# A change to a kernel

A Trainium2 kernel in raw Bass. Each change is traced through the code before it is run; then its result is given, and at the end why.

## The inputs

From the reference program:

~~~python
kernel_name = 'mk_xattn_seq_d2_seqx_r4_ddf4c1'
~~~

The reference program's inputs, by name, type and shape:

~~~text
x: float32 [4, 512, 256]
ctx_768: float32 [4, 1601, 192]
L0_xattn_Wq1: float32 [256, 1024]
L0_xattn_Wk1: float32 [256, 1024]
L0_xattn_Wv1: float32 [256, 1024]
L0_xattn_Wo1: float32 [1024, 256]
L0_xattn_bo1: float32 [256]
L0_xattn_Wq2: float32 [256, 1024]
L0_xattn_Wk2: float32 [192, 1024]
L0_xattn_Wv2: float32 [192, 1024]
L0_xattn_Wo2: float32 [1024, 256]
L0_xattn_bo2: float32 [256]
L0_xattn_Wp: float32 [256, 2048]
L0_xattn_bp: float32 [2048]
L0_xattn_Wf: float32 [1024, 256]
L0_xattn_bf: float32 [256]
L0_xattn_g1: float32 [256]
L0_xattn_b1: float32 [256]
L0_xattn_g2: float32 [256]
L0_xattn_b2: float32 [256]
L0_xattn_g3: float32 [256]
L0_xattn_b3: float32 [256]
L1_xattn_sq_w: float32 [256, 256]
L1_xattn_sk_w: float32 [256, 256]
L1_xattn_sv_w: float32 [256, 256]
L1_xattn_so_w: float32 [256, 256]
L1_xattn_so_b: float32 [256]
L1_xattn_cq_w: float32 [256, 256]
L1_xattn_ck_w: float32 [192, 256]
L1_xattn_cv_w: float32 [192, 256]
L1_xattn_co_w: float32 [256, 256]
L1_xattn_co_b: float32 [256]
L1_xattn_n1_g: float32 [256]
L1_xattn_n1_b: float32 [256]
L1_xattn_n2_g: float32 [256]
L1_xattn_n2_b: float32 [256]
L1_xattn_n3_g: float32 [256]
L1_xattn_n3_b: float32 [256]
L1_xattn_n4_g: float32 [256]
L1_xattn_n4_b: float32 [256]
L1_xattn_f1_w1: float32 [256, 1024]
L1_xattn_f1_b1: float32 [1024]
L1_xattn_f1_w2: float32 [1024, 256]
L1_xattn_f1_b2: float32 [256]
L1_xattn_f2_w1: float32 [256, 1024]
L1_xattn_f2_b1: float32 [1024]
L1_xattn_f2_w2: float32 [1024, 256]
L1_xattn_f2_b2: float32 [256]
~~~

## The kernel

This version passes the check below. Parts that the changes do not touch are left out, as marked.

~~~python
import math
from contextlib import ExitStack, suppress
from typing import Callable, NamedTuple
import concourse.bass as bass
from concourse import mybir
F32 = mybir.dt.float32
F32R = mybir.dt.float32r
ALU = mybir.AluOpType
ACT = mybir.ActivationFunctionType
AX = mybir.AxisListType
P = 128
B = 4
NQ = 512
DIM = 256
KT = DIM // P
# ... lines 16 to 21 left out
FF = 1024
FT = FF // P
# ... lines 24 to 26 left out
BANK = 512
class Attention:
    def __init__(self, name, layer, keys, cross):
        self.name, self.layer, self.keys, self.cross = name, layer, keys, cross
# ... lines 31 to 35 left out
        self.NG = B * self.groups_b
        self.kp = keys + keys % 2
        self.NC = -(-keys // P)
        self.NCP = -(-self.NC // 2)
        self.U = self.NCP * self.G
        self.scale = self.dh ** -0.5
# ... lines 42 to 45 left out
    def chunk_rows(self, c):
        return min(P, self.keys - c * P)
# ... lines 48 to 79 left out
def words(ap):
    return ap.bitcast(F32) if ap.dtype == F32R else ap
class Program:
# ... lines 83 to 89 stand in the diff
        self.q, self.k, self.v, self.o = {}, {}, {}, {}
        for a in (SELF0, CROSS0, SELF1, CROSS1):
            self.q[a.name] = [dram(f"q_{p}_{a.name}", [a.NG, a.rows, NQ], F32) for p in ("hi", "lo")]
            self.k[a.name] = [dram(f"k_{p}_{a.name}", [a.NG, a.rows, a.kp], F32) for p in ("hi", "lo")]
            self.v[a.name] = dram(f"v_{a.name}", [B, P, a.NC, a.groups_b * P], F32)
# ... lines 95 to 97 left out
        self.fill = dram("fill", [32, 2, CROSS1.kp], F32)
# ... lines 99 to 105 left out
    def sem(self, name):
        handle = self.phase_sems.enter_context(self.nc.semaphore(name))
        self.handles.append(handle)
        return handle
    def start_phase(self):
        self.old_sems.close()
        self.done_sems.close()
        self.old_sems, self.old_handles = self.phase_sems, self.handles
        self.phase_sems, self.handles = ExitStack(), []
    def join_phase(self):
        self.kept = self.phase_sems, self.handles
        self.phase_sems, self.handles = self.done_sems, []
    def end_join(self):
        self.done_handles = self.handles
# ... lines 120 to 129 left out
    def put(self, name, shape, dt, at):
        with ExitStack() as below:
            if at:
                below.enter_context(self.nc.sbuf_tensor(f"below_{name}", [P, at // 4], F32))
            return below.enter_context(self.nc.sbuf_tensor(name, shape, dt))
    def vcol(self, name, t):
        at = VEC_AT[name] + t
# ... lines 137 to 178 left out
def wide_projection(pr, name, block, attention, attn, x_in, after=None, x_out=None, fill=False):
# ... lines 180 to 184 left out
    cross = a.cross
# ... lines 186 to 188 left out
    VH = 2
    vw = a.inner // VH
    LAST = B - 1
    NX = 1 if after else 2
    NZ = 1 if after else 2
    ND, NA = 4, 4
    SPL, VPL = 6, 4
    OP = 2
    qs = [("q", m) for m in range(qt)]
    ks = [("k", m) for m in range(qt * len(kcols))]
    vs = [("v", m) for m in range(a.NC * VH)]
    kvs = sorted(ks + vs, key=lambda step: (step[1] + 0.5) / len(ks if step[0] == "k" else vs))
# ... lines 201 to 203 left out
    def of(b, steps):
        return [(kind, m, b) for kind, m in steps] if 0 <= b < B else []
    front = [("after", 0), ("after", 1), ("residual", 0)]
    mean, var_, scale, shift = ([(kind, 0)] for kind in ("mean", "var", "scale", "shift"))
    context = [("context", 0), ("context", 1)]
    def sem(what):
        return pr.sem(f"{name}_{what}")
    w_raw = [sem(f"w_raw{s}") for s in range(8)]
    w_hi, w_split = sem("w_hi"), sem("w_split")
    x_loaded, x_stored, x_summed = ([sem(f"{what}{n}") for n in range(NX)] for what in
# ... lines 214 to 218 left out
    centred, squared, inverted = sem("centred"), sem("squared"), sem("inverted")
    rooted, scaled = sem("rooted"), sem("scaled")
    z_hi_done, z_done, hi_done = sem("z_hi_done"), sem("z_done"), sem("hi_done")
    split_stored = [sem(f"split_stored{s}") for s in range(SPL)]
    v_stored = [sem(f"v_stored{s}") for s in range(VPL)]
# ... lines 224 to 229 left out
    with ExitStack() as st:
        def sb(what, shape, dt=F32):
# ... lines 232 to 318 left out
        else:
# ... lines 320 to 334 left out
            for b in range(B):
                now = qs + kvs
# ... lines 337 to 345 left out
        split_no = {step: n for n, step in enumerate(s for s in steps if s[0] in "qk")}
# ... lines 347 to 368 left out
        def product5(out, x_, xsl, y, ysl):
            pairs = [(x_[0][:, 0], y[0][:, 0]), (x_[0][:, 0], y[1][:, 0]), (x_[1][:, 0], y[0][:, 0]),
                     (x_[0][:, 1], y[0][:, 1])]
            rest = (x_[0], y[1]) if x_ is not c else (x_[1], y[0])
# ... lines 373 to 377 left out
        def _(sp):
# ... lines 379 to 407 left out
            for step in steps:
                kind, m, b = step
                if kind == "load_o":
                    part = slice(m * OP, (m + 1) * OP)
# ... lines 412 to 497 left out
        def _(pe):
# ... lines 499 to 506 left out
            for step in steps:
                kind, m, b = step
                if kind == "after" and b == 0:
                    if m:
                        continue
                    outs = [free_d(("after", t, b)) for t in range(KT)]
# ... lines 513 to 622 left out
        def _(dve):
            for step in steps:
# ... lines 625 to 641 left out
                        dve.wait_ge(d_tile, d_no["after", t, b] + 1)
                        nc.vector.scalar_tensor_tensor(out=xb[:, t, :], in0=d_bank(("after", t, b)),
                                                       scalar=pr.vcol(after[2], t), in1=x_from[:, t, :],
                                                       op0=ALU.add, op1=ALU.add).then_inc(x_summed[0], 1)
                    dve.wait_ge(x_summed[0], KT * (b + 1))
                    dve.sem_inc(d_read, KT)
                elif kind == "mean":
# ... lines 649 to 651 left out
                    for half in HALVES:
# ... lines 653 to 655 left out
                        last.then_inc(centred, 1)
                    dve.wait_ge(centred, 2 * b + 2)
# ... lines 658 to 676 left out
                elif kind == "shift":
                    for n, half in enumerate(HALVES):
                        dve.wait_ge(z_hi_done, 2 * b + n + 1)
# ... lines 680 to 688 left out
                elif kind in ("q", "k"):
                    n, w = split_no[step], NQ if kind == "q" else k_place(m)[2]
                    dve.wait_ge(hi_done, n + 1)
                    nc.vector.tensor_tensor(sp_lo[:, n % SPL, 0:w], d_bank(step)[:, 0:w],
                                            sp_hi[:, n % SPL, 0:w].bitcast(F32), ALU.subtract).then_inc(d_read, 1)
# ... lines 694 to 712 left out
def tile_bytes(shape):
    return 4 * math.prod(shape[1:])
def narrow_slots(a):
# ... lines 716 to 721 stand in the diff
    dead = (len(order) - 1) * slot
    late = dead + slot + tile_bytes([P, 4, 4, BANK])
    tail = late + 3 * 4 * tile_bytes([P, NQ]) + tile_bytes([P, NQ])
# ... lines 725 to 727 left out
def feed_phase(pr, name, after, ff, attn=None, x_in=None, x_out=None, before=None, block=None):
# ... lines 729 to 733 left out
    cross = a is not None and a.cross
# ... lines 735 to 738 left out
    NV = a.NC if attn else 0
    LAST = B - 1
    qs = [("q", m) for m in range(qt)]
    ks = [("k", m) for m in range(qt * len(kcols))]
    vs = [("v", ch) for ch in range(NV)]
# ... lines 744 to 746 left out
    def front(b):
        return [("after", 0, b), ("after", 1, b), ("residual", 0, b)] if b < B else []
    def norm(ln, b, part):
        return [(part, ln, b)] if 0 <= b < B else []
    def of(b, steps):
        return [(kind, m, b) for kind, m in steps] if 0 <= b < B else []
    def gates(b, m0, m1):
        return of(b, [("gate", m) for m in range(m0, m1)])
    kvs = sorted(ks + vs, key=lambda step: (step[1] + 0.5) / len(ks if step[0] == "k" else vs))
    outs = [("gate_end", 0), ("out", 0), ("out", 1), ("store_x", 0)]
    def window_plain(b):
        return (gates(b + 1, 0, 3) + front(b + 2) + gates(b + 1, 3, 4) + norm(0, b + 2, "mean")
                + gates(b + 1, 4, 6) + norm(0, b + 2, "var") + gates(b + 1, 6, FT) + of(b + 1, outs[:1])
                + norm(0, b + 2, "scale") + of(b + 1, outs[1:2]) + norm(0, b + 2, "shift") + of(b + 1, outs[2:]))
    def window_self(b):
        held = of(b - 1, qs + ks) if b == LAST else []
# ... lines 763 to 783 stand in the diff
    GR = 2 if geglu else 3
    SPL = 4 if cross else 3
    VPL = 8 if cross else 4
    NR = 16 if before else 8
    NO = 2 if before and not cross else 1
    EARLY = 0
    OP = 2
# ... lines 791 to 794 left out
    def o_next(b):
        return [e for e in range(b + 1, B) if o_at(e) == o_at(b)][:1]
    def sem(what):
        return pr.sem(f"{name}_{what}")
    w_hi, w_split = sem("w_hi"), sem("w_split")
    x_loaded, x_stored = sem("x_loaded"), sem("x_stored")
# ... lines 801 to 805 left out
    HALVES = [slice(0, NQ // 2), slice(NQ // 2, NQ)]
    x_summed, centred = sem("x_summed"), sem("centred")
    squared, inverted, rooted, scaled = sem("squared"), sem("inverted"), sem("rooted"), sem("scaled")
    z_hi_done, z_done = sem("z_hi_done"), sem("z_done")
# ... lines 810 to 816 stand in the diff
        def put(what, shape, dt, at):
            return pr.put(f"{name}_{what}", shape, dt, at)
        def sb(what, shape, dt=F32):
            if not before:
                return st.enter_context(nc.sbuf_tensor(f"{name}_{what}", shape, dt))
            if geglu:
                starts[what] = 1024 * WP_AT[what]
                return put(what, shape, dt, starts[what])
            region = region_of.get(what, "top")
            at = room_at[region]
            room_at[region] += tile_bytes(shape)
            assert room_at[region] <= room_ends[region], (name, what, region)
            starts[what] = at
# ... lines 830 to 866 left out
        if attn:
            sp_hi, sp_lo = sb("split_hi", [P, SPL, NQ], F32R), sb("split_lo", [P, SPL, NQ], F32R)
            v_sb = sb("v_sb", [P, VPL, a.groups_b * P])
            if cross:
# ... lines 871 to 874 left out
                if before:
                    ctx_raw = put("ctx_raw", [P, 2, SCP], F32, starts["c_lo"])
        if before and geglu:
            raw_rooms = put("w_raw", [P, 5, 1024], F32, starts["split_hi"])
        if before:
            with nc.psum_tensor(f"{name}_ps", [P, ND + NA, BANK], F32) as ps:
# ... lines 881 to 886 stand in the diff
        for which, hi, lo, p, t, n in weights:
            src = pr.ins[which].rearrange("(t p) n -> p t n", p=p)
            for_context = cross and which in attn[4:6]
            step = 1 if for_context else max(1, 1024 // n)
            for t0 in range(0, t, step):
                for n0 in range(0, n, 1024):
                    t1, n1 = min(t, t0 + step), min(n, n0 + 1024)
                    stacked = for_context and t0 == 1
                    pieces.append((src[:, t0:t1, n0:n1], hi[:, t0:t1, n0:n1], lo[:, t0:t1, n0:n1],
                                   p, t1 - t0, n1 - n0, stacked))
            split_by[which] = len(pieces)
        if before and geglu:
            EARLY = split_by[after[1]]
# ... lines 900 to 902 left out
        elif before:
            EARLY = split_by[attn[5]] if cross else len(pieces) - 1
# ... lines 905 to 948 left out
        split_no = {step: n for n, step in enumerate(s for s in steps if s[0] in "qk")}
        v_no = {step: n for n, step in enumerate(s for s in steps if s[0] == "v")}
        ln_no = {step[1:]: n for n, step in enumerate(s for s in steps if s[0] == "mean")}
# ... lines 952 to 962 left out
        def load_early(sp):
            for i in early:
                load_piece(sp, i)
            if cross:
                sp.dma_start(ctx_raw[:], pr.ins["ctx"][0]).then_inc(ctx_loaded, 16)
        def load_first(sp):
# ... lines 969 to 971 left out
            for n, loaded in enumerate(o_first):
                for h in range(2):
                    sp.dma_start(words(o[0][h][:, n * OP:(n + 1) * OP]), pr.o[after[0].name][h][n * OP:(n + 1) * OP]
                                 .rearrange("g p n -> p g n")).then_inc(loaded, 16)
# ... lines 976 to 1010 left out
        if before:
            n_early = split_by[ff[3]] if geglu else EARLY
            early, late = range(n_early), range(n_early, EARLY)
# ... lines 1014 to 1026 left out
        def product5(out, x_, xsl, y, ysl):
            pairs = [(x_[0][:, 0], y[0][:, 0]), (x_[0][:, 0], y[1][:, 0]), (x_[1][:, 0], y[0][:, 0]),
                     (x_[0][:, 1], y[0][:, 1])]
            rest = (x_[0], y[1]) if x_ is not c else (x_[1], y[0])
            pairs.append(tuple(t[:, 1] for t in rest))
# ... lines 1032 to 1037 stand in the diff
                sp.dma_start(x_from[:], x_in[b]).then_inc(x_loaded, 16)
            def load_context(b):
                sp.dma_start(ctx_raw[:], pr.ins["ctx"][b]).then_inc(ctx_loaded, 16)
            def store_split(step, scr, m, c0, w):
                n, b = split_no[step], step[2]
                sp.wait_ge(d_read, d_no[step] + 1)
                for part, src in zip(scr, (sp_hi, sp_lo)):
                    flat = part.rearrange("(b g) r s -> b (g r) s", b=B)
                    sp.dma_start(flat[b, m * P:(m + 1) * P, c0:c0 + w], words(src[:, n % SPL, 0:w]))\
                        .then_inc(split_stored[n % SPL], 16)
# ... lines 1048 to 1056 left out
            else:
                load_x(0)
                load_pieces(None, w_o)
                for n, loaded in enumerate(o_first):
                    for h in range(2):
                        sp.dma_start(words(o[0][h][:, n * OP:(n + 1) * OP]), pr.o[after[0].name][h][n * OP:(n + 1) * OP]
                                     .rearrange("g p n -> p g n")).then_inc(loaded, 16)
                load_pieces(w_o, w_last)
            for step in steps:
# ... lines 1066 to 1078 left out
                elif kind == "residual" and b < LAST:
                    sp.wait_ge(x_summed, KT * (b + 1))
# ... lines 1081 to 1085 left out
                elif kind == "store_x":
                    for t in ([slice(0, KT)] if b < LAST else [slice(t, t + 1) for t in range(KT)]):
                        sp.wait_ge(d_read, d_no["out", t.stop - 1, b] + 1)
                        sp.dma_start(x_out[b][:, t], x[b % 2][:, t]).then_inc(x_stored, 16)
                elif kind == "q":
                    store_split(step, pr.q[a.name], m, 0, NQ)
                elif kind == "k":
                    store_split(step, pr.k[a.name], *k_place(m))
                elif kind == "v":
                    sp.wait_ge(a_read, a_no[step] + 1)
# ... lines 1096 to 1103 stand in the diff
                    sp.wait_ge(v_stored[s], 16 * len(range(s, len(v_no), VPL)))
        @block.gpsimd
        def _(pool):
            if not before:
                pr.clear_old(pool)
            if attn:
# ... lines 1110 to 1112 left out
                nc.gpsimd.memset(pad[:, :, 16:32], 0.0).then_inc(pad_done, 1)
                pool.wait_ge(pad_done, 1)
                nc.gpsimd.memset(pad[:, :, 16:17], 1.0).then_inc(pad_done, 1)
            if before and attn:
                pool.wait_ge(o_loaded[o_at(LAST)], 32 * o_loads(LAST))
                pr.clear(pool, pr.done_handles)
        @block.tensor
        def _(pe):
# ... lines 1121 to 1134 left out
            for step in steps:
# ... lines 1136 to 1149 left out
                                last = nc.tensor.matmul(d_bank(("after", t, b)), wo[wi][:, kt, t * P:(t + 1) * P],
                                                        o[0][yi][:, kt], start=(kt + wi + yi == 0),
                                                        stop=(kt == ko - 1 and wi == 1))
# ... lines 1153 to 1159 left out
                elif kind == "mean":
                    if m:
                        pe.wait_ge(d_read, d_no["out", KT - 1, b] + 1)
                    else:
                        pe.wait_ge(x_summed, KT * (b + 1))
                    statistic(free_d(step), x[b % 2])
                elif kind == "var":
                    pe.wait_ge(squared, 2 * ln_no[m, b] + 2)
                    statistic(free_d(step), sq)
                elif kind == "gate":
                    if m == 0:
                        pe.wait_ge(w_split, split_by[w_1])
                        pe.wait_ge(z_done, ln_no[0, b] + 1)
# ... lines 1173 to 1214 left out
        def _(act):
# ... lines 1216 to 1223 left out
            for step in steps:
# ... lines 1225 to 1231 left out
                elif kind == "mean":
                    for n, half in enumerate(HALVES):
                        act.wait_ge(centred, 2 * ln_no[m, b] + n + 1)
                        nc.scalar.activation(sq[:, :, half], xc[:, :, half], ACT.Square).then_inc(squared, 1)
                elif kind == "scale":
                    for n, half in enumerate(HALVES):
                        act.wait_ge(inverted, 2 * ln_no[m, b] + n + 1)
                        nc.scalar.activation(var[:, half], var[:, half], ACT.Sqrt).then_inc(rooted, 1)
                elif kind == "shift":
                    if m == 0 and b:
                        act.wait_ge(a_tile, a_no["gate", FT - 1, b - 1] + 1)
                        if geglu:
                            act.wait_ge(d_tile, d_no["gate", FT - 1, b - 1] + 1)
                    elif m and b and cross:
                        act.wait_ge(d_tile, d_no["q", qt - 1, b - 1] + 1)
                    elif m and b:
                        act.wait_ge(d_tile, d_no["k", len(ks) - 1, b - 1] + 1)
                        act.wait_ge(a_tile, v_last[b - 1] + 1)
                    for n, half in enumerate(HALVES):
                        act.wait_ge(scaled, 2 * ln_no[m, b] + n + 1)
# ... lines 1252 to 1254 left out
                        last.then_inc(z_hi_done, 1)
                elif kind == "gate":
                    g = gate_no(b, m)
                    act.wait_ge(a_tile, a_no[step] + 1)
                    if g >= GR and geglu:
                        act.wait_ge(d_read, d_no["gate", (g - GR) % FT, (g - GR) // FT] + 1)
                    elif g >= GR:
                        act.wait_ge(u_lo, g - GR + 1)
                    nc.scalar.activation(gate[:, g % GR, :], a_bank(step), ACT.Gelu,
                                         bias=pr.vcol(ff[4], FT * geglu + m)).then_inc(a_read, 1)
                    if m:
# ... lines 1266 to 1271 stand in the diff
                elif kind in ("q", "k"):
                    n, w = split_no[step], NQ if kind == "q" else k_place(m)[2]
                    act.wait_ge(d_tile, d_no[step] + 1)
                    if n >= SPL:
                        act.wait_ge(split_stored[n % SPL], 32 * (n // SPL))
                    nc.scalar.copy(sp_hi[:, n % SPL, 0:w], d_bank(step)[:, 0:w]).then_inc(hi_done, 1)
                elif kind == "v":
                    r, n = a.chunk_rows(m), v_no[step]
                    act.wait_ge(pad_done, 2)
                    if n >= VPL:
                        act.wait_ge(v_stored[n % VPL], 16 * (n // VPL))
                    act.wait_ge(a_tile, a_no[step] + 1)
                    dst = v_sb[0:r, n % VPL, :].rearrange("p (h m) -> p h m", m=32)[:, :, 0:16]
# ... lines 1285 to 1287 left out
        def _(dve):
# ... lines 1289 to 1292 left out
            for step in steps:
# ... lines 1294 to 1303 left out
                elif kind == "residual":
                    dve.wait_ge(x_loaded, 16 * (b + 1))
                    if b >= 2:
                        dve.wait_ge(x_stored, 16 * (b - 1))
                    for t in range(KT):
                        dve.wait_ge(d_tile, d_no["after", t, b] + 1)
                        nc.vector.scalar_tensor_tensor(out=xb[:, t, :], in0=d_bank(("after", t, b)),
                                                       scalar=pr.vcol(after[2], t), in1=x_from[:, t, :],
                                                       op0=ALU.add, op1=ALU.add).then_inc(x_summed, 1)
                    dve.wait_ge(x_summed, KT * (b + 1))
                    dve.sem_inc(d_read, KT)
                elif kind == "mean":
                    mean = d_bank(step)
                    for half in HALVES:
# ... lines 1318 to 1320 left out
                        last.then_inc(centred, 1)
                    dve.wait_ge(centred, 2 * ln_no[m, b] + 2)
# ... lines 1323 to 1328 left out
                elif kind == "scale":
                    for n, half in enumerate(HALVES):
                        dve.wait_ge(rooted, 2 * ln_no[m, b] + n + 1)
# ... lines 1332 to 1336 left out
                elif kind == "shift":
                    for n, half in enumerate(HALVES):
                        dve.wait_ge(z_hi_done, 2 * ln_no[m, b] + n + 1)
# ... lines 1340 to 1363 left out
                elif kind in ("q", "k"):
                    n, w = split_no[step], NQ if kind == "q" else k_place(m)[2]
                    dve.wait_ge(hi_done, n + 1)
                    nc.vector.tensor_tensor(sp_lo[:, n % SPL, 0:w], d_bank(step)[:, 0:w],
                                            sp_hi[:, n % SPL, 0:w].bitcast(F32), ALU.subtract).then_inc(d_read, 1)
def attend_narrow(pr, name, a, block, ahead):
    nc = pr.nc
    pr.join_phase()
    NC, KP, S, NB, NG = a.NC, a.kp, a.keys, a.NB, a.NG
    SLOTS = 3 if a.cross else 4
    RC = 4
# ... lines 1375 to 1382 left out
    LAST = a.chunk_rows(NC - 1)
    NV = 1 + (LAST < P)
# ... lines 1385 to 1395 left out
    unit_at = [unit_of(p) for p in range(NG * PAIRS)]
    def item_place(g):
        tau = unit_at[g // 2]
# ... lines 1399 to 1404 stand in the diff
        return pr.sem(f"{name}_{what}")
    loaded = [sem(f"loaded{s}") for s in range(SLOTS)]
    v_loaded = [sem(f"v_loaded{s}") for s in range(SLOTS)]
# ... lines 1408 to 1410 left out
    max_stored, row_loaded = ([sem(f"{what}{n}") for n in range(2)] for what in ("max_stored", "row_loaded"))
    st_done, exp_done, pv_done, pv_copied = sem("st_done"), sem("exp_done"), sem("pv_done"), sem("pv_copied")
    den_loaded, inv_loaded = ([sem(f"{what}{s}") for s in range(OS)] for what in ("den_loaded", "inv_loaded"))
# ... lines 1414 to 1420 left out
    with ExitStack() as st:
        def sb(what, shape, dt=F32):
            return st.enter_context(nc.sbuf_tensor(f"{name}_{what}", shape, dt))
        kst, qst, v = {}, {}, {}
        slot_order, shapes = narrow_slots(a)
        for s in slot_order:
# ... lines 1427 to 1432 stand in the diff
        sums = sb("sums", [P, NQ])
        blk_max = sb("blk_max", [P, 2, 16, NB]) if NB > 1 else None
        row_max = sb("row_max", [P, 2, 32])
# ... lines 1436 to 1445 left out
        def _(sp):
            def load_kq(n):
# ... lines 1448 to 1450 left out
                k_hi, k_lo = (t[n].rearrange("(j x) s -> x j s", j=2) for t in pr.k[a.name])
                q_hi, q_lo = (t[n].rearrange("(j x) s -> x j s", j=2) for t in pr.q[a.name])
                for part, (k_, q_) in enumerate(((k_hi, q_hi), (k_lo, q_hi), (k_hi, q_lo))):
                    sp.dma_start(words(kst[s][part:P:4]), k_).then_inc(loaded[s], 16)
                    sp.dma_start(words(qst[s][part:P:4]), q_).then_inc(loaded[s], 16)
# ... lines 1456 to 1458 left out
            def load_v(n):
                s, vs, full = n % SLOTS, v_of(n), NC - (LAST < P)
                if n >= SLOTS:
                    sp.wait_ge(pv_done, 2 * (n - SLOTS + 1) * NC)
                sp.dma_start(v[s][:, 0:full, :], vs[:, 0:full, :]).then_inc(v_loaded[s], 16)
                if full < NC:
                    sp.dma_start(v[s][0:LAST, full:NC, :], vs[0:LAST, full:NC, :]).then_inc(v_loaded[s], 16)
            def store_maxima(n):
                sp.wait_ge(turned, n + 1)
                if n >= 2:
                    sp.wait_ge(row_loaded[n % 2], 16 * (n // 2))
                sp.dma_start(pr.maxima[n % 2].rearrange("c (b i) -> b c i", b=4), row_turned[:, n % 2, :])\
                    .then_inc(max_stored[n % 2], 16)
            def load_maxima(n):
                sp.wait_ge(max_stored[n % 2], 16 * (n // 2 + 1))
                sp.dma_start(words(qst[n % SLOTS][63:P:64]),
                             pr.maxima[n % 2][0:16].rearrange("(r j t) i -> r j (t i)", r=2, j=2))\
                    .then_inc(row_loaded[n % 2], 16)
# ... lines 1477 to 1498 left out
            def store(n):
# ... lines 1500 to 1502 left out
                    sp.wait_ge(last_low, 1)
                for dst, src in zip(pr.o[a.name], (o_hi, o_lo)):
                    sp.dma_start(dst[n], words(src[:, n % OS, :])).then_inc(o_stored[n % OS], 16)
# ... lines 1506 to 1516 stand in the diff
                store_maxima(1)
            def groups_done(n):
                sp.wait_ge(st_done, n * E)
                sp.wait_ge(pv_done, 2 * n * NC)
            for i in range(NG + 3):
                if not a.cross and i == NG - 1:
# ... lines 1523 to 1525 left out
                    ahead.load_first(sp)
# ... lines 1527 to 1566 left out
        def _(pe):
            def bank_free(n):
                if n >= BANKS:
                    of_maxima, m = users[n - BANKS]
                    pe.wait_ge(item_read if of_maxima else exp_done, m + 1)
            def maxima(p0, p1):
# ... lines 1573 to 1580 stand in the diff
                    rows, at = slice(64 * r, 64 * r + 63), a.block_at[nb]
                    nc.tensor.matmul(ring[:, n % BANKS, 0:a.blk], qst[i % SLOTS][rows, j, t * P:(t + 1) * P],
                                     kst[i % SLOTS][rows, j, at:at + a.blk], start=True, stop=True)\
                        .then_inc(item_done, 1)
            def scores(i, ch, j):
                if ch == 0 and j == 0:
                    pe.wait_ge(row_loaded[i % 2], 16 * (i // 2 + 1))
                keys = a.chunk_rows(ch)
                for r in range(2):
# ... lines 1590 to 1593 left out
                    nc.tensor.matmul(ring[0:keys, n % BANKS, :], kst[i % SLOTS][rows, j, ch * P:ch * P + keys],
                                     qst[i % SLOTS][rows, j, :], start=True, stop=True).then_inc(st_done, 1)
            def values(tau, half):
                i, ch = divmod(tau, NC)
                keys, cols = a.chunk_rows(ch), slice(half * HALF, (half + 1) * HALF)
                if ch == 0:
                    cols = slice(0, NQ)
# ... lines 1601 to 1607 stand in the diff
                    pe.wait_ge(exp_done, 4 * (tau + 1))
                for h in range(4):
                    last = nc.tensor.matmul(pv[32 * h:32 * h + 32, cols], v[i % SLOTS][0:keys, ch, 32 * h:32 * h + 32],
                                            prob[0:keys, tau % RC, h, cols],
# ... lines 1612 to 1625 left out
                    values(tau - 1, 1)
            values(T - 1, 0)
            values(T - 1, 1)
# ... lines 1629 to 1635 stand in the diff
                act.wait_ge(pv_done, 2 * (i + 1) * NC)
                if i >= OS:
                    act.wait_ge(o_lo_done, i - OS + 1)
# ... lines 1639 to 1651 left out
            for tau in range(T):
# ... lines 1653 to 1660 left out
                for m in range(4):
                    e = 4 * tau + m
                    act.wait_ge(st_done, e + 1)
                    nc.scalar.activation(prob[0:keys, tau % RC, m, :], ring[0:keys, score_place(e) % BANKS, :],
                                         ACT.Exp, scale=a.scale).then_inc(exp_done, 1)
# ... lines 1666 to 1731 left out
def attend_then_feed(pr, attend, names, a, **feed):
    stage = feed_phase(pr, names[1], before=a, **feed)
    block, ahead = next(stage)
# ... lines 1735 to 1737 left out
def project_then_attend(pr, names, a, feed=None, **projection):
    with ExitStack() as st:
# ... lines 1740 to 1742 left out
        stage, ahead = None, None
        if feed:
            stage = feed_phase(pr, names[2], before=a, block=block, **feed)
            _, ahead = next(stage)
# ... lines 1747 to 1752 left out
def wide_stage(pr, name, a, block):
    nc = pr.nc
    LEADS = 1 if a.cross else 3
    NC, NCP, KP, S, NB, NG = a.NC, a.NCP, a.kp, a.keys, a.NB, a.NG
    SLOTS = 3 if a.cross else 5
    RC = 4
# ... lines 1759 to 1765 left out
    LAST = a.chunk_rows(NC - 1)
    NV = 1 + (LAST < P)
# ... lines 1768 to 1778 left out
    BASE = 2 * LEADS * PAIRS
    def cut(k):
        return min(pairs_by(k), pairs_by(k - 1) + 2)
    def bank_order():
        blocks = []
        for k in range(NS):
            for w in units(k):
                i, cp = divmod(w, NCP)
# ... lines 1787 to 1797 left out
    def sem(what):
        return pr.sem(f"{name}_{what}")
    loaded = [sem(f"loaded{s}") for s in range(SLOTS)]
    loaded2 = [sem(f"loaded_second{s}") for s in range(SLOTS)]
    v_loaded = [sem(f"v_loaded{s}") for s in range(SLOTS)]
# ... lines 1803 to 1812 left out
    with ExitStack() as st:
        top = 0
        def sb(what, shape, dt=F32):
# ... lines 1816 to 1820 left out
        kst, qst, k2, q2, v = {}, {}, {}, {}, {}
# ... lines 1822 to 1827 left out
        def rest():
            CS = 1 if a.cross else 2
            tiles = [sb("prob", [P, RC, 2, 2, BANK]), sb("prob_sum", [P, 2, 2, BANK]), sb("chunk_sum", [P, CS, 2, NQ])]
# ... lines 1831 to 1837 left out
        else:
            for s in (0, 1, 3):
                slot(s)
            with nc.sbuf_tensor(f"{name}_fill_rows", [32, 2, CROSS1.kp], F32) as fill_room:
# ... lines 1842 to 1856 left out
        def load_q(sp, n):
            s, q_hi = n % SLOTS, pr.q[a.name][0][n]
# ... lines 1859 to 1861 left out
        def load_second(sp, n):
            s, k_hi, q_lo = n % SLOTS, pr.k[a.name][0][n], pr.q[a.name][1][n]
            for dst, src in ((k2[s], k_hi), (q2[s], q_lo)):
                sp.dma_start(words(dst[0:64]), src.rearrange("(h r) s -> r h s", h=2)).then_inc(loaded2[s], 16)
        def load_v(sp, n):
            columns = slice(n % a.groups_b * P, (n % a.groups_b + 1) * P)
            vs = pr.v[a.name][n // a.groups_b][:, :, columns]
            s, full = n % SLOTS, NC - (LAST < P)
# ... lines 1870 to 1874 left out
        def store_maxima(engine, n):
            engine.wait_ge(turned, n + 1)
            if n >= 2:
                engine.wait_ge(row_loaded[n % 2], 16 * (n // 2))
            engine.dma_start(pr.maxima[n % 2].rearrange("c (b i) -> b c i", b=4), row_turned[:, n % 2, :])\
                .then_inc(max_stored[n % 2], 16)
        def load_maxima(engine, n):
            engine.wait_ge(max_stored[n % 2], 16 * (n // 2 + 1))
            engine.dma_start(words(q2[n % SLOTS][64:65]), pr.maxima[n % 2][0:8].rearrange("(o h t) i -> o h (t i)", o=1, h=2))\
                .then_inc(row_loaded[n % 2], 16)
# ... lines 1885 to 1916 left out
        drained, ahead = yield Lead(range(BASE), fill_room, pad, minus, load_kq, load_k, load_q, load_second, load_v, store_maxima,
# ... lines 1918 to 1933 left out
        def _(sp):
            def store(sp, n):
                sp.wait_ge(o_lo_done, n + 1)
                for dst, src in zip(pr.o[a.name], (o_hi, o_lo)):
                    sp.dma_start(dst[n], words(src[:, n % OS, :])).then_inc(o_stored[n % OS], 16)
            def at(step, n):
                if 0 <= n < NG:
                    step(sp, n)
# ... lines 1942 to 1953 left out
            for i in range(NG + 3):
                if ahead and i == NG - 1:
# ... lines 1956 to 1958 left out
                    ahead.load_first(sp)
                elif ahead and i == NG:
# ... lines 1961 to 1963 left out
                    ahead.load_second(sp)
                if a.cross:
                    if i:
# ... lines 1967 to 1974 stand in the diff
                        at(load_kq, i + SLOTS - 1)
                        at(load_second, i + SLOTS - 1)
                        at(load_v, i + SLOTS - 1)
                    at(store, i - 3)
            if not ahead:
# ... lines 1980 to 1982 left out
        def _(pool):
# ... lines 1984 to 1986 left out
            def add(i, m):
                cp, h = pool_sums[m]
                pool.wait_ge(exp_done, step_of(i, cp, 1, h) + 1)
# ... lines 1990 to 2018 left out
        def _(pe):
# ... lines 2020 to 2030 left out
            def scores(w, k, h):
                i, cp = divmod(w, NCP)
# ... lines 2033 to 2044 left out
            def values(w):
                i, cp = divmod(w, NCP)
                for ch in a.pair(cp):
# ... lines 2048 to 2054 left out
                    pe.wait_ge(exp_done, step_of(i, cp, ch % 2, 1) + 1)
# ... lines 2056 to 2081 left out
        def _(act):
# ... lines 2083 to 2092 left out
            def prob_free(w, h):
                i, cp = divmod(w, NCP)
                act.wait_ge(pv_done, i * NC + min(NC, 2 * cp + 2))
# ... lines 2096 to 2100 left out
            for w in range(T):
                i, cp = divmod(w, NCP)
# ... lines 2103 to 2108 left out
                elif ahead and w == T - 2:
                    for m in ahead.late:
                        ahead.round_piece(act, m)
                for ch in a.pair(cp):
                    keys = a.chunk_rows(ch)
                    for h in range(2):
                        if w >= RC and ch % 2 == 0:
                            prob_free(w - RC, h)
                        e = step_of(i, cp, ch % 2, h)
                        act.wait_ge(st_done, e + 1)
                        nc.scalar.activation(prob_of(w, h)[0:keys, ch % 2, :], ring[0:keys, score_bank(e), :],
                                             ACT.Exp, scale=a.scale).then_inc(exp_done, 1)
                if cp == 4 and i:
# ... lines 2122 to 2128 stand in the diff
            if not a.cross:
                raw_copy(NG - 2)
                high_part(NG - 2)
# ... lines 2132 to 2134 left out
        def _(dve):
# ... lines 2136 to 2154 left out
            def last_sum(i):
                cp = NCP - 1
                rows = a.chunk_rows(2 * cp)
                dve.wait_ge(exp_done, step_of(i, cp, 0, 1) + 1)
                dve.wait_ge(pool_sum, (i + 1) * len(pool_sums))
                nc.vector.tensor_tensor(prob_sum[0:rows, :, 0, :], prob_sum[0:rows, :, 0, :],
                                        prob[0:rows, (i * NCP + cp) % RC, :, 0, :], ALU.add).then_inc(dve_sum, 1)
# ... lines 2162 to 2178 left out
            def at(step, i):
                if 0 <= i < NG:
                    step(i)
# ... lines 2182 to 2219 left out
        pr = Program(nc, ins, out, keep)
# ... lines 2221 to 2269 left out
~~~

## The check

Each version is built for the chip and then run in the instruction-level simulator with its race detector on. The run must end, and the outputs must be finite and agree with the reference within bounds. A version can fail by a data race, a semaphore race, a deadlock, NaN or inf, wrong values, a read of memory that it has not written, or a refusal by the build. The simulator fills memory that was never written with NaN and refuses most reads of bytes that still belong to an earlier tile.

## Change 1, to the kernel above

~~~diff
--- before.py
+++ after.py
@@ -83,7 +83,7 @@
     def __init__(self, nc, ins, out, keep):
         self.nc, self.ins, self.out, self.keep = nc, ins, out, keep
         self.phase_sems, self.old_sems, self.handles, self.old_handles = ExitStack(), ExitStack(), [], []
-        self.done_sems, self.done_handles = ExitStack(), []
+        self.done_sems, self.done_handles, self.early = ExitStack(), [], {}
         def dram(name, shape, dt):
             return nc.dram_tensor(name, shape, dt, kind="Internal").ap()
         self.x = dram("x_scratch", [B, P, KT, NQ], F32)
@@ -716,6 +716,8 @@
     slots = 3 if a.cross else 4
     shapes = {"k_stack": [P, 2, a.kp], "q_stack": [P, 2, NQ], "v": [P, a.NC, P]}
     return [n % slots for n in range(a.NG - slots, a.NG)], shapes
+def led_groups(a):
+    return 1 if a.cross else 3
 def narrow_regions(a):
     order, shapes = narrow_slots(a)
     slot = sum(tile_bytes(shape) for shape in shapes.values())
@@ -763,21 +765,25 @@
         held_v = of(b - 1, vs) if b == LAST else []
         now = b if b != LAST - 1 else B
         return (gates(b + 1, 0, 1) + norm(1, b, "mean") + gates(b + 1, 1, 4) + held + norm(1, b, "var")
-                + gates(b + 1, 4, 5) + norm(1, b, "scale") + front(b + 2) + held_v + gates(b + 1, 5, 7)
-                + norm(1, b, "shift") + gates(b + 1, 7, FT) + of(b + 1, outs[:1]) + norm(0, b + 2, "mean") + of(now, qs + ks)
+                + of(b if b == LAST else B, [("early_kq", 0)]) + gates(b + 1, 4, 5) + norm(1, b, "scale") + front(b + 2)
+                + held_v + of(b if b == LAST else B, [("early_kq", 1)]) + gates(b + 1, 5, 7)
+                + norm(1, b, "shift") + of(b if b == LAST else B, [("early_kq", 2)]) + gates(b + 1, 7, FT) + of(b + 1, outs[:1]) + norm(0, b + 2, "mean") + of(now, qs + ks)
                 + norm(0, b + 2, "var") + of(now, vs) + norm(0, b + 2, "scale") + of(b + 1, outs[1:2])
                 + norm(0, b + 2, "shift") + of(b + 1, outs[2:]))
     def window_cross(b):
         held, now = (b, B) if b == LAST else (B, b if b else B)
         return (gates(b + 1, 0, 1) + norm(1, b, "mean") + of(b if b else B, [("context", 0)]) + gates(b + 1, 1, 2)
                 + of(b if b else B, [("context", 1)]) + gates(b + 1, 2, 4) + of(held, kvs[:9]) + norm(1, b, "var")
-                + of(held, kvs[9:15]) + gates(b + 1, 4, 6) + norm(1, b, "scale") + of(held, kvs[15:])
+                + of(held, kvs[9:11] + [("early_part", 0)] + kvs[11:13] + [("early_part", 1)] + kvs[13:15])
+                + gates(b + 1, 4, 6) + norm(1, b, "scale")
+                + of(held, kvs[15:17] + [("early_part", 2)] + kvs[17:19] + [("early_fill", 0)] + kvs[19:])
                 + front(b + 2) + gates(b + 1, 6, FT) + of(b + 1, outs[:1]) + norm(1, b, "shift")
                 + norm(0, b + 2, "mean") + of(now, kvs[:13]) + norm(0, b + 2, "var")
                 + of(now, kvs[13:]) + of(now + 1, [("load_context", 0)]) + of(b, qs) + norm(0, b + 2, "scale")
                 + of(b + 1, outs[1:2]) + norm(0, b + 2, "shift") + of(b + 1, outs[2:]))
     def takes_d(kind):
         return kind in ("after", "mean", "var", "q", "k", "out") or (kind == "gate" and geglu)
+    LED = led_groups(a) if attn else 0
     def takes_a(kind):
         return kind in ("gate", "v")
     ND, NA = 4, 4
@@ -810,7 +816,7 @@
     u_hi, u_lo, hi_done = sem("u_hi"), sem("u_lo"), sem("hi_done")
     split_stored = [sem(f"split_stored{s}") for s in range(SPL)]
     v_stored = [sem(f"v_stored{s}") for s in range(VPL)]
-    pad_done = sem("pad_done")
+    pad_done, early_loaded = sem("pad_done"), sem("early_loaded")
     with ExitStack() as st:
         room_at, room_ends = narrow_regions(before) if before and not geglu else ({}, {})
         region_of = {what: region for region, tiles in FEED_PLACES.get(name, {}).items() for what in tiles}
@@ -881,6 +887,34 @@
                 pass
         else:
             ps = st.enter_context(nc.psum_tensor(f"{name}_ps", [P, ND + NA, BANK], F32))
+        early_tiles, at = {}, 0
+        if attn:
+            order, shapes = narrow_slots(a)
+            for s in order:
+                tiles = []
+                for what, shape in shapes.items():
+                    tiles.append(put(f"early_{what}{s}", shape, F32 if what == "v" else F32R, at) if s < LED else None)
+                    at += -(-tile_bytes(shape) // 32) * 32
+                early_tiles[s] = tiles
+            pr.early[a.name] = early_tiles
+        def early_part(engine, n, part):
+            k_tile, q_tile, _ = early_tiles[n]
+            k_hi, k_lo = (t[n].rearrange("(j x) s -> x j s", j=2) for t in pr.k[a.name])
+            q_hi, q_lo = (t[n].rearrange("(j x) s -> x j s", j=2) for t in pr.q[a.name])
+            k_, q_ = ((k_hi, q_hi), (k_lo, q_hi), (k_hi, q_lo))[part]
+            engine.dma_start(words(k_tile[part:P:4]), k_).then_inc(early_loaded, 16)
+            engine.dma_start(words(q_tile[part:P:4]), q_).then_inc(early_loaded, 16)
+        def early_fill(engine, n):
+            k_tile, q_tile, _ = early_tiles[n]
+            engine.dma_start(words(k_tile[3:P:4]), pr.fill[:, :, 0:a.kp]).then_inc(early_loaded, 16)
+            engine.dma_start(words(q_tile[3:P:4]), pr.fill[:, :, 0:NQ]).then_inc(early_loaded, 16)
+        def early_v(engine, n):
+            vs, rest = pr.v[a.name][0][:, :, n * P:(n + 1) * P], a.chunk_rows(a.NC - 1)
+            full = a.NC - (rest < P)
+            engine.dma_start(early_tiles[n][2][:, 0:full, :], vs[:, 0:full, :]).then_inc(early_loaded, 16)
+            if full < a.NC:
+                engine.dma_start(early_tiles[n][2][0:rest, full:a.NC, :], vs[0:rest, full:a.NC, :])\
+                    .then_inc(early_loaded, 16)
         pieces, split_by = [], {}
         if before and geglu:
             weights.sort(key=lambda w: w[0] != ff[3])
@@ -1032,6 +1066,11 @@
             for n, (p_, r_) in enumerate(pairs):
                 last = nc.tensor.matmul(out, p_[:, xsl], r_[:, ysl], start=(n == 0), stop=(n == 4))
             return last
+        def first_stored(engine):
+            for n in range(SPL):
+                engine.wait_ge(split_stored[n], 32 * len(range(n, len(split_no) // B, SPL)))
+            for n in range(VPL):
+                engine.wait_ge(v_stored[n], 16 * len(range(n, NV, VPL)))
         @block.sync
         def _(sp):
             def load_x(b):
@@ -1096,8 +1135,20 @@
                     r, n = a.chunk_rows(m), v_no[step]
                     sp.dma_start(pr.v[a.name][b, 0:r, m, :], v_sb[0:r, n % VPL, :])\
                         .then_inc(v_stored[n % VPL], 16)
+                elif kind == "early_kq":
+                    if m == 0:
+                        first_stored(sp)
+                        sp.wait_ge(x_summed, KT * B)
+                    for part in range(3):
+                        early_part(sp, m, part)
+                    early_fill(sp, m)
+                    early_v(sp, m)
             sp.wait_ge(x_stored, 16 * (B - 1 + KT))
             if attn:
+                if cross:
+                    sp.wait_ge(z_hi_done, 2 * len(ln_no))
+                    early_v(sp, 0)
+                sp.wait_ge(early_loaded, 16 * LED * (9 if a.chunk_rows(a.NC - 1) == P else 10))
                 for s in range(SPL):
                     sp.wait_ge(split_stored[s], 32 * len(range(s, len(split_no), SPL)))
                 for s in range(VPL):
@@ -1266,6 +1317,14 @@
                         u_round(b, m - 1)
                 elif kind == "gate_end":
                     u_round(b, FT - 1)
+                elif kind == "early_part":
+                    if m == 0:
+                        first_stored(act)
+                        act.wait_ge(x_stored, 16 * (B - 1 + KT))
+                        act.wait_ge(centred, 2 * len(ln_no))
+                    early_part(act, 0, m)
+                elif kind == "early_fill":
+                    early_fill(act, m)
                 elif kind == "context":
                     if b or not before:
                         round_context(act, m, b)
@@ -1399,6 +1458,9 @@
         return g + (0 if tau < 0 else 4 * tau + (2 if g // 2 < cut(tau) else 4))
     users = {score_place(e): (0, e) for e in range(4 * T)}
     users.update({item_place(g): (1, g) for g in range(2 * NG * PAIRS)})
+    LED = led_groups(a)
+    def loads(i):
+        return i // SLOTS + (0 if i % SLOTS < LED else 1)
     def by_turns(i):
         return not a.cross or i == NG - 1
     def sem(what):
@@ -1427,6 +1489,8 @@
             kst[s] = sb(f"k_stack{s}", shapes["k_stack"], F32R)
             qst[s] = sb(f"q_stack{s}", shapes["q_stack"], F32R)
             v[s] = sb(f"v{s}", shapes["v"])
+            if s < LED:
+                kst[s], qst[s], v[s] = pr.early[a.name][s]
         prob = sb("prob", [P, RC, 4, BANK])
         o_full, inv = sb("o_full", [P, OS, NQ]), sb("inv", [P, OS, NQ])
         o_hi, o_lo = sb("o_hi", [P, OS, NQ], F32R), sb("o_lo", [P, OS, NQ], F32R)
@@ -1506,11 +1570,10 @@
             def at(step, n):
                 if 0 <= n < NG:
                     step(n)
-            for n in range(SLOTS - 1):
+            for n in range(LED, SLOTS - 1):
                 load_kq(n)
                 load_v(n)
-                if n == 0:
-                    ahead.load_early(sp)
+            ahead.load_early(sp)
             store_maxima(0)
             load_maxima(0)
             if not a.cross:
@@ -1573,8 +1636,9 @@
                 for g in range(2 * p0, 2 * p1):
                     i, j, t, nb, r = item_of(g)
                     if g % NI == 0:
-                        pe.wait_ge(loaded[i % SLOTS], 16 * 6 * (i // SLOTS + 1))
-                        if i < SLOTS:
+                        if loads(i):
+                            pe.wait_ge(loaded[i % SLOTS], 16 * 6 * loads(i))
+                        if LED <= i < SLOTS:
                             pe.wait_ge(filled[i], 32)
                     n = item_place(g)
                     bank_free(n)
@@ -1601,7 +1665,8 @@
                     if half == 1:
                         return
                 if ch == 0 and half == 0:
-                    pe.wait_ge(v_loaded[i % SLOTS], 16 * NV * (i // SLOTS + 1))
+                    if loads(i):
+                        pe.wait_ge(v_loaded[i % SLOTS], 16 * NV * loads(i))
                     if i:
                         pe.wait_ge(pv_copied, i)
                 if half == 0:
@@ -1629,7 +1694,7 @@
         @block.scalar
         def _(act):
             def fill_rows():
-                for s in range(SLOTS):
+                for s in range(LED, SLOTS):
                     act.dma_start(words(kst[s][3:P:4]), pr.fill[:, :, 0:KP]).then_inc(filled[s], 16)
                     act.dma_start(words(qst[s][3:P:4]), pr.fill[:, :, 0:NQ]).then_inc(filled[s], 16)
             def raw_copy(i):
@@ -1967,8 +2032,9 @@
                         at(load_kq, i + SLOTS - 1)
                     at(load_second, i + SLOTS - 1)
                     at(load_v, i + SLOTS - 1)
-                    at(store_maxima, i + 1)
-                    at(load_maxima, i + 1)
+                    if i:
+                        at(store_maxima, i + 1)
+                        at(load_maxima, i + 1)
                     at(store, i - 2)
                 else:
                     if i:
@@ -2122,7 +2188,11 @@
                     high_part(i - 1)
                 elif cp == NCP - 1 and not a.cross and i >= 2:
                     high_part(i - 2)
-                if not a.cross and cp == 0 and LEADS <= i + 1 < NG:
+                if a.cross and i == 0 and cp == 5:
+                    store_maxima(act, 1)
+                elif a.cross and i == 0 and cp == 6:
+                    load_maxima(act, 1)
+                elif not a.cross and cp == 0 and LEADS <= i + 1 < NG:
                     load_maxima(act, i + 1)
                 elif not a.cross and cp == 1 and LEADS <= i + 2 < NG:
                     store_maxima(act, i + 2)
~~~

### Trace

1. The diff, hunk by hunk.
- `Program`: adds `self.early`.
- `led_groups`: LED = 1 for cross, 3 for self.
- Windows: add `early_kq` 0..2 (self) and `early_part` 0..2 plus `early_fill` (cross), only at b = LAST.
- New semaphore `early_loaded`.
- `early_tiles` placed by `put` from byte 0; loaders `early_part`, `early_fill`, `early_v`.
- `first_stored` waits on `split_stored`, `v_stored`.
- SP: `early_kq` loads; a tail `early_v(sp, 0)` for cross; a final wait on `early_loaded`.
- ACT: `early_part`, `early_fill` for cross.
- `attend_narrow`: `loads(i)`; slots below LED take the early tiles; their first `load_kq`, `load_v`, `fill_rows` and PE waits go.
- `wide_stage`: cross maxima of group 1 move from SP to ACT at cp 5 and 6.

2. Do the early tiles sit where the attention slots sit? Both loops walk `narrow_slots` order from the bottom of SBUF. `q_stack` is 2·512·4 = 4096 bytes. `groups_b` is left out; with NG = 16, self order is 0,1,2,3 and cross order is 1,2,0. In `attend_narrow` the `sb` tiles are still allocated, so `prob` and later tiles keep their places. Slots ≥ LED could overlap an early tile only if the rounding to 32 differs from the allocator's. `kp` is even, so `k_stack` is 8·kp bytes, a multiple of 16, which the rounding lifts to 32. Agreement with the allocator is not printed. No new space is held, since `put` releases at once.

3. Which feed tiles lie under the early tiles? For `before and geglu` the places are `1024 * WP_AT[what]`; otherwise `FEED_PLACES` regions, or plain allocation order. All three are left out. What the printed waits retire can be listed instead.
- Self, SP: `x_summed ≥ KT * B` = 8. Every `after` matmul and every residual is complete, so `wo`, `o` and `x_from` are dead. DVE's `out` steps raise `d_read`, and the printed residual is the only increment of `x_summed`: 2 per batch, 8 in all.
- In window LAST, gates(4) is empty, so earlier gate work is issued. The feed-forward weights of batch 3 are retired through `store_x`, where SP waits `d_read ≥ d_no["out", t, 3] + 1` in window 2, before `early_kq`. That covers `out` matmuls and the gates they depend on.
- Three self slots with 512 keys take 3·(4096 + 4096 + 2048) = 30720 bytes at the bottom. The q/k/v weights, `x`, `xc`, `z` are still live; whether they start above 30720 is not printed.
- Cross, ACT: `x_stored ≥ 16 * 7`, `centred ≥ 2 * len(ln_no)`; SP adds `z_hi_done` full before `early_v`. These match particular tiles whose addresses are not printed.

4. Is `x_stored ≥ 112` reachable and unambiguous? Stores: batches 0..2 one DMA each (48), batch 3 two DMAs (32). That gives 16·(3 + 2) = 80. Correction to step 3: `B - 1 + KT` = 5, so the wait is 80, the final total, the same value SP waits on at its tail. `store_x` for batch 3 falls in window 2, ahead of `early_part` in window 3. `centred` reaches its total at `norm(1, 3, "mean")`, first in window 3, and up to that point DVE needs only ACT work placed before `early_part`. No cycle forms.

5. Does `first_stored` cover what is read? Early groups 0..2 (self) and 0 (cross) belong to batch 0, provided groups_b ≥ 3. Batch 0's q/k steps must be the first `len(split_no)//B` in numbering.
- Self: window 0 has `now = 0`, so batch 0's qs + ks come first. With SPL = 3 and 4 splits per batch, the waits are 64, 32, 32.
- Cross: batch 0's kvs are in the prologue (left out), `of(0, qs)` in window 0, and batch 1's kvs in window 1. Batch 0 is numbered first.
- v: `v_no` 0..NV−1 are batch 0, and the wait is 16 per store in the slot.

6. Can those waits be met by other increments? By window 3 the semaphores are well past these values. Each value is a generation boundary of its slot. The Trainium skill, DMA: Bandwidth & Descriptors, warns that a shared semaphore can be filled by a later DMA's early completions. Here the next generation in a slot is issued only after ACT's `wait_ge(split_stored[n % SPL], 32 * (n // SPL))`, followed by `hi_done` and `d_read`, or `v_stored` likewise, followed by `a_read`. So generation k is complete before k+1 starts, and the value 32k identifies it.

7. Count of `early_loaded`. Per group: 3 parts × 2 + fill 2 + v 1 or 2 = 9 or 10 DMAs. Self: 16·3·9 = 432 with full chunks. Cross: ACT issues 6 + 2, SP issues 1 or 2, total 16·(9 or 10). It is waited once, at its total. Partitions `part:P:4` and `3:P:4` are disjoint. ACT's early DMAs do not depend on SP's tail. The removed PE waits on `loaded`, `filled`, `v_loaded` are replaced by this SP wait plus the phase boundary; that boundary is left out, and `join_phase` joins attention to the following feed, not the preceding one. `pr.fill` is written in the first wide stage, before any feed.

8. `loads(i)` by hand. Self, SLOTS 4, LED 3: i = 0,1,2 → 0; i = 3 → 1; i = 4 → 1; i = 7 → 2; i = 15 → 4. Slot 0 is loaded in-phase at n = 4, 8, 12, so i = 4 waits 96 and i = 12 waits 288. Slot 3 at 3, 7, 11, 15; `range(3, 3)` is empty as slot 3 was never in the prologue. Cross, SLOTS 3: i = 0 → 0, i = 1 → 1, i = 3 → 1, i = 4 → 2; the prologue loads n = 1 only. `load_v` guards on `pv_done`, independent of load counts. The guard in `load_kq` is left out. `load_maxima(0)` writes rows 63 and 127 of `qst[0]`, also written by `early_fill`; formerly `turned` implied `filled[0]`, now the order comes from the `early_loaded` total.

9. Wide cross: SP skips group 1's maxima; ACT stores at cp 5 and loads at cp 6, so NCP ≥ 7 is needed. The slices `kvs[19:]` and a prologue split at 13 suggest many key chunks; VPL = 8 and the existing `cp == 4` agree, the number itself is not printed. `store_maxima(act, 1)` waits `turned ≥ 2`. PE's maxima for group 1 need banks freed by exps; if `turned` needed an exp beyond cp 5, ACT would block, and `pairs_by` is left out. `load_maxima(act, 1)` writes `q2[1][64:65]`, apart from `load_second`'s rows 0:64. SP's later `store_maxima(3)` waits `row_loaded[1] ≥ 16`, and `load_maxima(3)` waits 32: both counts are unchanged. DMA issue from ACT is legal HWDGE.

10. Weighing. Every count that can be formed agrees, and no printed line shows a race or a cycle. The open places rest on unprinted layouts and the wide schedule. The riskiest new access is the self `early_kq` overwrite of feed-phase bytes while the phase runs, closed by `sp.wait_ge(x_summed, KT * B)` with the earlier `store_x` waits; next is ACT's `turned` wait. The forecast is a pass, with an overlap race the likeliest alternative.

Verdict before the run: it passes the check (chance of passing: 62 in 100).

### Result

The version passed the check. It also gave the right result on a Trainium2 chip.

## Why change 1 passed

A near version read memory that it had not written, or went out of bounds:

~~~text
RuntimeError: Attempt to read data for sbuf tensor a2_q_stack0 (id: 324) accessed memory that's potentially conflicting with
  - p2_early_q_stack0 (line 134, 
~~~

From that version to this one:

~~~diff
--- before.py
+++ after.py
@@ -84,5 +84,5 @@
         self.nc, self.ins, self.out, self.keep = nc, ins, out, keep
         self.phase_sems, self.old_sems, self.handles, self.old_handles = ExitStack(), ExitStack(), [], []
-        self.done_sems, self.done_handles = ExitStack(), []
+        self.done_sems, self.done_handles, self.early = ExitStack(), [], {}
         def dram(name, shape, dt):
             return nc.dram_tensor(name, shape, dt, kind="Internal").ap()
@@ -897,4 +897,5 @@
                     at += -(-tile_bytes(shape) // 32) * 32
                 early_tiles[s] = tiles
+            pr.early[a.name] = early_tiles
         def early_part(engine, n, part):
             k_tile, q_tile, _ = early_tiles[n]
@@ -1489,4 +1490,6 @@
             qst[s] = sb(f"q_stack{s}", shapes["q_stack"], F32R)
             v[s] = sb(f"v{s}", shapes["v"])
+            if s < LED:
+                kst[s], qst[s], v[s] = pr.early[a.name][s]
         prob = sb("prob", [P, RC, 4, BANK])
         o_full, inv = sb("o_full", [P, OS, NQ]), sb("inv", [P, OS, NQ])
~~~

The change fills the first LED attention slots during the feed phase, through tiles named `early_{what}{s}` that `put` places over the bytes the slots take later. `attend_narrow` drops the first `load_kq` and `load_v`, and `fill_rows`, for `s < LED`, so the first maxima matmul reads `qst[0]` with no load of its own phase behind it. The deciding rule is the simulator's, stated in the check and shown by the message: most reads are refused while the bytes still belong to an earlier tile.

In the near version `qst[s]` stayed the new `sb(f"q_stack{s}", ...)` tile. The bytes under `a2_q_stack0` had been written as `p2_early_q_stack0`, which is the pair the message names; the reader is likely that first matmul. In the original kernel each slot was loaded under its own name first.

Here `pr.early[a.name] = early_tiles` publishes the handles, and `kst[s], qst[s], v[s] = pr.early[a.name][s]` makes attention read under the name and address that were written. The `sb` calls still run, so later tiles keep their places. Completion rests on the total wait on `early_loaded` (432 for self with full chunks) and the unprinted phase boundary. Whether the near version would harm a chip depends on the addresses agreeing: not run.

The trace in hindsight. The forecast was right, but the trace ranked feed-phase overlap as the main risk; the rebinding to `pr.early[a.name][s]` was only listed in step 1, never tested for who wrote those bytes under that name.

Step 4 opens with "`x_stored ≥ 112`" from step 3's "16 * 7"; the value is 16·5 = 80, corrected there. Step 9's "a prologue split at 13" is not in the printed code: `kvs[:13]` and `kvs[13:]` stand in `window_cross`, and the prologue is left out.

Steps 2, 3, 7 and 9 rested on left-out layouts, the phase boundary and `pairs_by`; NG = 16 and 512 keys were guesses. The pass settles the overlap and the `turned` wait for these inputs.

To carry over. When loads move into an earlier phase under new tile names and the later phase drops its own first loads, check that the later phase reads through those same handles, not through freshly allocated tiles over the same bytes.
